# A change to a kernel

A Trainium2 kernel in raw Bass. Each change is traced through the code before it is run; then its result is given, and at the end why.

## The inputs

From the reference program:

~~~python
kernel_name = 'mk_adaln_d1_jaxref_r4_ee8f5a'
_drawn_inputs = setup_inputs
def setup_inputs(seed: int=0):
    np.random.seed(seed)
    _w = jnp.asarray
    def _L0_attn_setup():
        import jax, jax.numpy as jnp
        import numpy as np
        DIM = 256
        HEADS = 16
        HEAD_DIM = DIM // HEADS
        SCALE = float(HEAD_DIM ** (-0.25))
        ROPE_BASE = 10000.0
        def apply_rope(x):
            B, N, H, D = x.shape
            half = D // 2
            inv_freq = 1.0 / ROPE_BASE ** (jnp.arange(half, dtype=jnp.float32) / half)
            freqs = jnp.arange(N, dtype=jnp.float32)[:, None] * inv_freq[None, :]
            cos = jnp.cos(freqs)[None, :, None, :].astype(x.dtype)
            sin = jnp.sin(freqs)[None, :, None, :].astype(x.dtype)
            x1, x2 = (x[..., :half], x[..., half:])
            return jnp.concatenate([x1 * cos - x2 * sin, x1 * sin + x2 * cos], axis=-1)
        key = jax.random.key(seed)
        k1, k2, k3 = jax.random.split(key, 3)
        x = jax.random.normal(k1, (4, 1024, DIM), dtype=jnp.float32)
        w_qkv = jax.random.normal(k2, (DIM, 3 * DIM), dtype=jnp.float32) * 0.02
        w_out = jax.random.normal(k3, (DIM, DIM), dtype=jnp.float32) * 0.02
        return {'x': x, 'w_qkv': w_qkv, 'w_out': w_out}
    _L0_attn_in = _L0_attn_setup()
    def _L0_ffn_setup():
        import jax, jax.numpy as jnp
        import numpy as np
        B, S, D, H, E = (2, 512, 256, 1024, 8)
        key = jax.random.key(seed)
        k0, k1, k2, k3 = jax.random.split(key, 4)
        x = jax.random.normal(k0, (B, S, D), dtype=jnp.float32)
        router_w = jax.random.normal(k1, (E, D), dtype=jnp.float32) * 0.02
        w1 = jax.random.normal(k2, (E, D, H), dtype=jnp.float32) * 0.02
        w2 = jax.random.normal(k3, (E, H, D), dtype=jnp.float32) * 0.02
        return {'x': x, 'router_w': router_w, 'w1': w1, 'w2': w2}
    _L0_ffn_in = _L0_ffn_setup()
    _L0_c = _w((lambda *s: np.random.randn(*s).astype(np.float32) * 0.05)(8, 256))
    _L0_wmod = _w((lambda *s: np.random.randn(*s).astype(np.float32) * 0.05)(256, 6 * 256) * 256 ** (-0.5))
    _d = {'L0_attn_x': _L0_attn_in['x'], 'L0_attn_w_qkv': _L0_attn_in['w_qkv'], 'L0_attn_w_out': _L0_attn_in['w_out'], 'L0_ffn_router_w': _L0_ffn_in['router_w'], 'L0_ffn_w1': _L0_ffn_in['w1'], 'L0_ffn_w2': _L0_ffn_in['w2'], 'L0_c': _L0_c, 'L0_wmod': _L0_wmod}
    _x0 = _d['L0_attn_x']
    _d['L0_attn_x'] = jax.random.normal(jax.random.fold_in(jax.random.key(seed), 1), (8, 512, 256), dtype=_x0.dtype)
    del _x0
    return _d
def setup_inputs(seed=0):
    import zlib
    import numpy as np
    out = dict(_drawn_inputs(seed))
    spreads = {}
    factors = {'L0_attn_w_qkv': 8.0,
     'L0_attn_w_out': 8.0,
     'L0_ffn_router_w': 3.299,
     'L0_ffn_w1': 2.946,
     'L0_ffn_w2': 2.867,
     'L0_c': 2.839,
     'L0_wmod': 2.832}
    for name, (base, spread) in spreads.items():
        noise = np.random.default_rng([zlib.crc32(name.encode()), seed]).standard_normal(out[name].shape)
        drawn = base * np.exp(spread * noise) if base else spread * noise
        out[name] = jnp.asarray(drawn.astype(out[name].dtype))
    for name, factor in factors.items():
        out[name] = (out[name] * factor).astype(out[name].dtype)
    return out
~~~

## The kernel

This version passes the check below. Parts that the changes do not touch are left out, as marked.

~~~python
from contextlib import ExitStack
import numpy as np
import concourse.bass as bass
from concourse import mybir
ALU = mybir.AluOpType
ACT = mybir.ActivationFunctionType
# ... lines 7 to 12 stand in the diff
B, S, D = 8, 512, 256
NH, HD = 16, 16
E, H = 8, 1024
KT = D // P
MT = H // P
CPB = S // P
NC = B * CPB
T = B * S
VW = HD + 1
HG = 8
EW = KT * H
PIECE = 2 * EW // CPB
CUT = PIECE // 2
MAXB = (2 * T + E * (P - 1)) // P
# ... lines 27 to 32 stand in the diff
WS = 64.0
Q_SCALE = float(HD ** -0.25)
# ... lines 35 to 47 stand in the diff
AHEAD = 5
class At:
    def __init__(self, b, c, unroll):
# ... lines 51 to 53 left out
        self.pairs = self.b * (unroll // 2) + self.c // 2
# ... lines 55 to 60 left out
def wait(eng, sem, value, most=None):
    if isinstance(value, int):
        if most is not None:
            value = min(value, most)
        if value <= 0:
            return
    eng.wait_ge(sem, value)
def adaln_block(nc, x, w_qkv, w_out, router_w, w1, w2, c_in, wmod, rope_cos, rope_sin, out):
    ctx = ExitStack()
    with ctx:
        def sb(name, shape, dt=F32):
            return ctx.enter_context(nc.sbuf_tensor(name, shape, dt))
        def sem(name):
            return ctx.enter_context(nc.semaphore(name))
        bank = [ctx.enter_context(nc.psum_tensor(f"bank{i}", [P, 512], F32)) for i in range(3)]
        hidden = [ctx.enter_context(nc.psum_tensor(f"hidden{g}", [P, 2, 512], F32)) for g in range(2)]
        bank += [hidden[g][:, i, :] for g in range(2) for i in range(2)]
        bank.append(ctx.enter_context(nc.psum_tensor("bank7", [P, 512], F32)))
        mod_d = nc.dram_tensor("mod_rows", (B, 6 * D), F32, kind="Internal").ap()
        rows_d = nc.dram_tensor("ffn_rows", (T, 2 * D), F32, kind="Internal").ap()
        w1s = [[[sb(f"w1{part}_k{k}_{g}", [P, E * CUT], F16) for g in range(2)] for k in range(KT)]
               for part in ("hi", "lo")]
        w2s = [sb(f"w2_{j}", [P, E * 2 * CUT], F16) for j in range(MT // 2)]
        stage = sb("stage", [P, 2, PIECE])
        ident16 = sb("ident16", [P, P], F16)
# ... lines 86 to 93 stand in the diff
        wqlo = sb("wqlo", [P, KT, 3 * D], F16)
        wohi = sb("wohi", [P, KT, D], F16)
        wolo = sb("wolo", [P, KT, D], F16)
        rwhi = sb("rwhi", [P, KT, E], F16)
# ... lines 98 to 101 left out
        logits = sb("logits", [P, E, NC])
        xt = sb("xt", [P, 2 * CPB * D])
        st = sb("st", [P, 2, 6])
# ... lines 105 to 115 stand in the diff
        kst = sb("kst", [P, NH, 4, HD], F16)
# ... lines 117 to 131 stand in the diff
        tile_f = sb("tile_f", [P, NC])
        id1 = sb("id1", [P, NC])
        small = feat[:, 0:14 * NC].rearrange("p (k i) -> p k i", k=14)
        slot_i = ra[:, 0:4 * NC].bitcast(I32).rearrange("p (u k i) -> p u k i", u=2, k=2)
# ... lines 136 to 141 left out
        def halves(t):
            return t.rearrange("p (q n) -> p q n", q=2)
        xg = [t[:, q * 2 * D:(q + 1) * 2 * D] for t in (xt, stage[:, :, :].rearrange("p q n -> p (q n)"))
              for q in range(GB // 2)]
# ... lines 146 to 158 stand in the diff
        rev = sb("rev", [P, E])
        def late(t, lo, n, rows=P):
            half = t.shape[1] // 2
            return t[:, half:2 * half].bitcast(F32)[0:rows, lo:lo + n]
# ... lines 163 to 170 left out
        ident = late(w2s[3], 1024, P)
        iota_i = late(w2s[3], 1152, P).bitcast(I32)
        tile_i = late(w2s[3], 1280, NC).bitcast(I32)
        cT = late(w2s[3], 1312, KT * B).rearrange("p (k b) -> p k b", k=KT)
        gate_s = late(w1s[1][0][0], 512, D, B)
# ... lines 176 to 183 stand in the diff
        s_modb = sem("s_modb")
        s_modg = sem("s_modg")
# ... lines 186 to 188 left out
        s_row = [sem("s_row0"), sem("s_row1")]
# ... lines 190 to 259 left out
            return t.rearrange("p (m n) -> p m n", m=4)
        block = ctx.enter_context(nc.Block())
# ... lines 262 to 268 stand in the diff
        @block.vector
        def _(dve):
# ... lines 271 to 307 left out
            dve.wait_ge(s_pool, POOL_CONST)
            def stats(src, k, done):
                v.bn_stats(st[:, k, :], src).then_inc(a_[done], 1)
            def mean_var(m, k, ready, free, done):
                wait(dve, a_[ready], m.n + 1)
# ... lines 313 to 318 stand in the diff
            def modulated(m, k, dst, rows, centre, ready, done):
                wait(dve, a_[centre], m.n + 1)
                wait(dve, a_[ready], m.n + 1)
                v.scalar_tensor_tensor(out=dst, in0=dst, scalar=rstd[:, k:k + 1], in1=rows[:, 0:D],
                                       op0=ALU.mult, op1=ALU.add).then_inc(a_[done], 1)
            def low(dst, src, high, done):
                v.tensor_tensor(dst, src, high, ALU.subtract).then_inc(a_[done], 1)
            def first_stats(m):
                wait(dve, s_x[m.c], 16 * (m.b + 1))
                stats(x_slot(m), 0, "st")
# ... lines 329 to 335 stand in the diff
            def first_modulated(m):
                modulated(m, 0, h[:, :], mod_a, "xc", "rs", "h")
                if isinstance(m.n, int) and m.n == 0:
                    dve.wait_ge(s_pe, PE_MOD)
                    modulation((("ga", None), ("sb", 0.0), ("cb", 1.0), ("gb", None)))
                    marks["mod"] = link.n
            def v_low(m):
                wait(dve, a_["vhi"], m.n + 1)
                v.scalar_tensor_tensor(out=v16[:, m.c, 1, :, 0:HD],
                                       in0=bank[2][:, 0:D].rearrange("p (h d) -> p h d", d=HD), scalar=1.0 / WS,
                                       in1=v16[:, m.c, 0, :, 0:HD], op0=ALU.mult, op1=ALU.subtract)\
                    .then_inc(a_["vlo"], 1)
# ... lines 348 to 385 stand in the diff
                wait(dve, a_["sth"], (CPB - 1) * m.b + m.c + 1)
                v.tensor_tensor(own(state[:, m.p, 1, :], 0), own(bank[4][:, 0:NH * VW], 0),
                                own(state[:, m.p, 0, :], 0), ALU.subtract)
                low(own(state[:, m.p, 1, :], 1), own(bank[4][:, 0:NH * VW], 1), own(state[:, m.p, 0, :], 1), "stl")
            sums = bank[7][:, 0:NH * VW].rearrange("p (h w) -> p h w", w=VW)
            def denominator(m):
                wait(dve, a_["pv1"], m.n + 1)
                v.tensor_scalar(den[:, 0, :], sums[:, :, HD], DEN_MIN, None, ALU.max).then_inc(a_["den"], 1)
            def quotient(m):
                wait(dve, a_["den"], m.n + 1)
# ... lines 396 to 402 stand in the diff
            def gated(m):
                wait(dve, a_["pj"], m.n + 1)
                wait(dve, s_out[m.p], 16 * m.pairs)
                wait(dve, s_modg, 16 * (m.b + 1))
                v.scalar_tensor_tensor(out=x1[:, m.p, :], in0=bank[2][:, 0:D], scalar=1.0 / WS,
                                       in1=mod_g[:, :], op0=ALU.mult, op1=ALU.mult).then_inc(a_["t1"], 1)
            def second_stats(m):
                wait(dve, a_["x1"], m.n + 1)
                stats(x1[:, m.p, :], 1, "st2")
            def second_centre(m):
                wait(dve, a_["mv2"], m.n + 1)
                wait(dve, a_["h2lo"], m.n)
# ... lines 415 to 417 left out
            def weights_low(m, half, done):
                wait(dve, a_["whi"], m.n + 1)
                carry(dve)
                v.scalar_tensor_tensor(out=piece(m, 1, half), in0=staged(m, half), scalar=WS,
                                       in1=piece(m, 0, half), op0=ALU.mult, op1=ALU.subtract)\
# ... lines 423 to 429 stand in the diff
                "h2": lambda m: modulated(m, 1, h2[:, :], mod_b, "xc2", "rs2", "h2"),
                "wlo": lambda m: weights_low(m, 0, "wlo"), "wlo2": lambda m: weights_low(m, 1, "wlo2")}))
# ... lines 432 to 444 left out
            top, rs, best, r1, r2, cw1, cw2 = (row(k) for k in range(7))
            m1, m2 = row(7), row(8)
            start, cnt, nblk, nblk_c, base = (small[:, k, 0:E] for k in range(9, 14))
            prob, shifted, oh1, oh2, eq, sel, tot, slots = (full(k) for k in range(8))
            lg = logits[:, :, :]
            dve.wait_ge(a_["lge"], NC)
# ... lines 451 to 549 left out
            def step_c(a):
# ... lines 551 to 565 left out
                if m.inside(MAXB):
                    wait(dve, c_["xT"], m.n + 1)
                    wait(dve, c_["hB"], m.n - 1)
                    v.tensor_copy(x16[:, m.p, :], bank[7 * m.p][:, 0:D].bitcast(F16)).then_inc(c_["xTe"], 1)
                if a.inside(MAXB):
                    for g, ready, done in ((0, "lA", "sA"), (1, "lB", "sB")):
                        wait(dve, c_[ready], a.n + 1)
                        dst = g32[:, a.p, g * 512:g * 512 + 512]
                        v.tensor_tensor(four(dst), quarters(g)[:, :, 0, :], four(h_low[g]), ALU.add)\
                            .then_inc(c_[done], 1)
                    for g, ready, done in ((0, "gA", "glA"), (1, "gB", "glB")):
                        wait(dve, c_[ready], a.n + 1)
                        wait(dve, c_["y"], a.n - 1)
                        h_ = slice(g * 512, g * 512 + 512)
                        v.tensor_tensor(glo[:, a.p, h_], g32[:, a.p, h_], ghi[:, a.p, h_], ALU.subtract)\
                            .then_inc(c_[done], 1)
            steps_c(dve, step_c)
        @block.gpsimd
        def _(pool):
            link = Chain(pool, s_pool)
            g = nc.gpsimd
            for t in (ones, before, causal):
# ... lines 588 to 603 stand in the diff
            assert link.n == POOL_CONST, link.n
            link(g.iota(tile_i[:, :], pattern=[[P, NC]], base=0, channel_multiplier=0))
            link(g.tensor_copy(tile_f[:, :], tile_i[:, :]))
            link(g.iota(tile_i[:, :], pattern=[[P, NC]], base=1, channel_multiplier=1))
# ... lines 608 to 630 stand in the diff
                wait(pool, a_["ahi"], m.n + 1)
                wait(pool, a_["aT"], m.n)
                low(a16[:, 1, :], attn[:, :], a16[:, 0, :], "alo")
            def h_low(m):
# ... lines 635 to 647 stand in the diff
            def rotated(m):
# ... lines 649 to 657 stand in the diff
                wait(pool, b_["block"], a.n + 1)
                wait(pool, b_["mm"], a.n - 1)
                for q, val in enumerate((id1[:, i].rearrange("p (k i) -> p k i", k=1).broadcast_to([P, 2, 2]),
                                         small[:, 5:7, i])):
                    last = g.tensor_tensor(b_rhs[:, a.p, :, :, q, :], b_block[:, a.p, :, :, :],
                                           val.rearrange("p k (i u) -> p k i u", u=1).broadcast_to([P, 2, 2, TB]),
                                           ALU.mult)
                last.then_inc(b_["rhs"], 1)
            steps_b(pool, two_chunks)
            pool.wait_ge(s_row[0], 16 * (NC // 2))
            pool.wait_ge(s_row[1], 16 * (NC // 2))
# ... lines 669 to 695 left out
        def _(act):
            v = nc.scalar
            def copy(out_, in_, scale=1.0):
                return v.activation(out_, in_, ACT.Copy, scale=scale)
# ... lines 700 to 702 left out
            for k in range(KT):
                copy(wqhi[:, k, :], wq_raw[k], WS).then_inc(s_act, 1)
            act.wait_ge(s_ld["wo"], 16)
            copy(wohi[:, :, :], wo_raw, WS).then_inc(s_act, 1)
            act.wait_ge(s_pool, POOL_CONST)
            def parts(t):
                return t.bitcast(F16).rearrange("p (q n) -> p q n", q=2)
            def earlier_done(m):
                prev = m.back(1)
                if prev.inside(NC) and prev.c > 0:
                    wait(act, a_["ear"], (CPB - 1) * prev.b + prev.c)
            def h_high(m):
                wait(act, a_["h"], m.n + 1)
                wait(act, a_["hT"], m.n)
                copy(h16[:, 0, :], h[:, :]).then_inc(a_["hhi"], 1)
            def h_copy(m):
                wait(act, a_["hT"], m.n + 1)
                wait(act, a_["v"], m.n)
                copy(hT[:, :, :], parts(bank[0][:, 0:D])).then_inc(a_["hTe"], 1)
            def v_high(m):
                wait(act, a_["v"], m.n + 1)
# ... lines 724 to 737 stand in the diff
                    wait(act, a_["state"], (CPB - 1) * prev.b + prev.c + 1)
                f = feat[:, :].rearrange("p (q h u d) -> p q h u d", q=2, h=NH, u=1)
                copy(qst[:, :, 0:3:2, :], f[:, 0].broadcast_to([P, NH, 2, HD]))
                copy(kst[:, :, 0:2, :], f[:, 1].broadcast_to([P, NH, 2, HD])).then_inc(a_["shi"], 1)
            def q_copy(m):
                wait(act, a_["Tq"], m.n + 1)
# ... lines 744 to 753 stand in the diff
                wait(act, a_["state"], (CPB - 1) * m.b + m.c + 1)
                earlier_done(m)
                copy(own(state[:, m.p, 0, :], 0), own(bank[4][:, 0:NH * VW], 0))
                copy(own(state[:, m.p, 0, :], 1), own(bank[4][:, 0:NH * VW], 1)).then_inc(a_["sth"], 1)
            def attention_high(m):
                wait(act, a_["at"], m.n + 1)
                wait(act, a_["aT"], m.n)
                copy(a16[:, 0, :], attn[:, :]).then_inc(a_["ahi"], 1)
            def attention_copy(m):
# ... lines 763 to 773 stand in the diff
                copy(h2T[:, :, :], parts(bank[0][:, 0:D])).then_inc(a_["h2Te"], 1)
            def logits_out(m):
                wait(act, a_["lg"], m.n + 1)
                copy(logits[:, :, bass.ds(m.n, 1)], bank[0][:, 0:E].rearrange("p (e u) -> p e u", u=1), 1.0 / WS)\
                    .then_inc(a_["lge"], 1)
            def weights_high(m):
                wait(act, s_w[m.p], 16 * (m.pairs + 1))
# ... lines 781 to 789 stand in the diff
            v.activation(flat[:, 0:256], flat[:, 256:512], ACT.Exp).then_inc(s_act, 1)
            def step_c(a):
                m = a.back(2)
                if m.inside(MAXB):
                    wait(act, c_["y"], m.n + 1)
                    wait(act, c_["yw"], m.n)
                    copy(y_low, bank[1 + m.p][:, D:2 * D]).then_inc(c_["yl"], 1)
                if a.inside(MAXB):
                    for g, ready, freed, done in ((0, "hA", "sA", "lA"), (1, "hB", "sB", "lB")):
                        wait(act, c_[ready], a.n + 1)
                        wait(act, c_[freed], a.n)
                        copy(four(h_low[g]), quarters(g)[:, :, 1, :]).then_inc(c_[done], 1)
                    for g, ready, done in ((0, "sA", "gA"), (1, "sB", "gB")):
                        h_ = slice(g * 512, g * 512 + 512)
                        wait(act, c_[ready], a.n + 1)
                        wait(act, c_["y"], a.n - 1)
                        v.activation(ghi[:, a.p, h_], g32[:, a.p, h_], ACT.Gelu, scale=1.0 / WS)
                        v.activation(g32[:, a.p, h_], g32[:, a.p, h_], ACT.Gelu, scale=1.0 / WS)\
                            .then_inc(c_[done], 1)
            steps_c(act, step_c)
        @block.tensor
        def _(pe):
# ... lines 812 to 816 left out
            pe.wait_ge(s_pool, POOL_CONST)
            pe.wait_ge(s_dve, marks["silu"])
            pe.wait_ge(s_ld["rw"], 16)
            for i, src in enumerate((c_silu, rw_raw)):
                for k in range(KT):
                    o = (i * KT + k) * B
                    last = t.transpose(bank[0][:, o:o + B], src[:, k * P:(k + 1) * P], ident[0:B, 0:B])
            last.then_inc(s_pe, 1)
            pe.wait_ge(s_dve, marks["t"])
            pe.wait_ge(s_ld["wmod"], 16 * KT * 3)
            for j in range(3):
                for k in range(KT):
                    last = t.matmul(bank[MOD_BANK[j]][0:B, :], cT[:, k, :], wmod_raw[k][j],
                                    start=(k == 0), stop=(k == KT - 1))
                if j != 1:
                    last.then_inc(s_pe, 1)
            pe.wait_ge(s_dve, marks["wo"])
            def scores(m, g):
                if g == 0:
# ... lines 836 to 850 stand in the diff
                    return
                wait(pe, a_["at"], m.n)
                wait(pe, a_["stl"], (CPB - 1) * m.b + m.c)
                for j in range(NH // 2):
                    two = slice(2 * j * VW, (2 * j + 2) * VW)
                    for i in range(2):
                        last = t.matmul(bank[7][:, two], qstT[:, j * P:(j + 1) * P], state[:, 1 - m.p, i, two],
# ... lines 858 to 874 stand in the diff
                    last = t.transpose(dst[:, :].bitcast(F16)[:, j * P:(j + 1) * P], src[:, j * P:(j + 1) * P],
                                       ident16[:, :])
                return last
            def flat3(t_):
                return t_.rearrange("p q n -> p (q n)")
            def flat4(t_):
                return t_.rearrange("p h c d -> p (h c d)")
            def product(dst, xT_, whi, wlo, n):
                for k in range(KT):
                    c_k = slice(k * P, (k + 1) * P)
                    last = mm3(dst, xT_[:, 0, c_k], xT_[:, 1, c_k], whi[:, k, n], wlo[:, k, n],
                               start=(k == 0), stop=(k == KT - 1))
                return last
            def bank_free(m, *users):
                for name, after in users:
                    u = m.back(-after)
                    if u.inside(NC):
                        wait(pe, a_[name], u.n + 1)
                        return
            def h_transpose(m):
                wait(pe, a_["hlo"], m.n + 1)
                bank_free(m, ("h2Te", -5), ("aTe", -4), ("hTe", -1))
# ... lines 897 to 927 stand in the diff
                wait(pe, a_["alo"], m.n + 1)
                bank_free(m, ("hTe", 3), ("h2Te", -2), ("aTe", -1))
                transpose_parts(bank[0], flat3(a16[:, :, :])).then_inc(a_["aT"], 1)
# ... lines 931 to 936 stand in the diff
                bank_free(m, ("lge", -1), ("aTe", 1))
                transpose_parts(bank[0], flat3(h2_16[:, m.p, :, :])).then_inc(a_["h2T"], 1)
            def router(m):
                wait(pe, a_["h2Te"], m.n + 1)
                bank_free(m, ("aTe", 2))
                product(bank[0][:, 0:E], h2T, rwhi, rwlo, slice(0, E)).then_inc(a_["lg"], 1)
# ... lines 943 to 952 left out
            def two_chunks(a):
                wait(pe, b_["place"], a.n + 1)
                wait(pe, b_["rhs"], a.n + 1)
                for j in range(4):
                    k, i = j // 2, j % 2
                    last = t.matmul(bank[7][:, 0:2 * TB], b_place[:, a.p, k, i, :],
# ... lines 959 to 975 left out
            def step_c(a):
# ... lines 977 to 983 left out
                if a.inside(MAXB):
                    e = expert[a.c]
                    wait(pe, c_["xTe"], a.n + 1)
                    for mt in range(MT):
# ... lines 988 to 991 left out
                        for k in range(KT):
# ... lines 993 to 996 left out
                            last = t.matmul(dst[:, P:2 * P], w1s[1][k][g][:, w_], both[:, 0, :],
# ... lines 998 to 1001 left out
                if m.inside(MAXB):
# ... lines 1003 to 1005 left out
                    for mt in range(MT):
# ... lines 1007 to 1012 left out
                        last = t.matmul(y[:, D:2 * D], glo[:, m.p, c_m], w2s[mt // 2][:, bass.ds(w_, D)],
# ... lines 1014 to 1116 left out
~~~

## The check

Each version is built for the chip and then run in the instruction-level simulator with its race detector on. The run must end, and the outputs must be finite and agree with the reference within bounds. A version can fail by a data race, a semaphore race, a deadlock, NaN or inf, wrong values, a read of memory that it has not written, or a refusal by the build. The simulator fills memory that was never written with NaN and refuses most reads of bytes that still belong to an earlier tile.

## Change 1, to the kernel above

~~~diff
--- before.py
+++ after.py
@@ -7,6 +7,7 @@
 AX_X = mybir.AxisListType.X
 F32 = mybir.dt.float32
 F16 = mybir.dt.float16
+BF16 = mybir.dt.bfloat16
 I32 = mybir.dt.int32
 U32 = mybir.dt.uint32
 P = 128
@@ -27,6 +28,7 @@
 UC = 8
 TB = -(-MAXB // UC) * UC
 LN_EPS = 1e-5
+MASKED = -1e30
 DEN_MIN = 1e-6
 TOP_EPS = 1e-9
 GATE_MIN = 0.25
@@ -35,13 +37,13 @@
 LAG_A = 5
 ORDER_PE = (("pv1", 3), ("h2T", 5), ("earlier", 2), ("state", 1), ("hT", 0), ("Tq", 1), ("qk", 0), ("v", 0),
             ("Tk", 1), ("pv0", 2), ("aT", 3), ("sc0", 1), ("pj", 3), ("lg", 5), ("sc1", 1))
-ORDER_DVE = (("t1", 4), ("stats", 0), ("mv", 0), ("den", 3), ("xc", 0), ("at", 3), ("h", 0), ("sloq", 1),
-             ("m1", 2), ("stl", 1), ("stats2", 4), ("mv2", 4), ("xc2", 4), ("wlo2", 1), ("rope", 0),
-             ("kTs", 1), ("vlo", 0), ("h2", 4), ("wlo", 0), ("m0", 1), ("f", 0))
-ORDER_POOL = (("x1", 4), ("rs", 0), ("slok", 1), ("hlo", 0), ("ml0", 2), ("alo", 3), ("rs2", 4), ("R", 0),
-              ("ml1", 2), ("h2lo", 4))
-ORDER_ACT = (("shi", 1), ("mh0", 2), ("ahi", 3), ("hhi", 0), ("h2Te", 5), ("sth", 1), ("hTe", 0), ("qTs", 1),
-             ("mh1", 2), ("whi", 0), ("vhi", 0), ("aTe", 3), ("exp", 0), ("h2hi", 4), ("lge", 5))
+ORDER_DVE = (("t1", 4), ("stats", 0), ("mv", 0), ("den", 3), ("ve", 0), ("at", 3), ("xc", 0), ("h", 0),
+             ("m1", 2), ("stl", 1), ("stats2", 4), ("mv2", 4), ("vlo", 0), ("ve2", 4), ("xc2", 4), ("wlo2", 1), ("rope", 0),
+             ("kTs", 1), ("h2", 4), ("wlo", 0), ("m0", 1), ("f", 0))
+ORDER_POOL = (("x1", 4), ("rs", 0), ("slo", 1), ("hlo", 0), ("rs2", 4), ("alo", 3), ("R", 0), ("h2hi", 4),
+              ("h2lo", 4))
+ORDER_ACT = (("shi", 1), ("rl1", 2), ("ahi", 3), ("hhi", 0), ("h2Te", 5), ("sth", 1), ("hTe", 0), ("qTs", 1),
+             ("whi", 0), ("vhi", 0), ("v32", 0), ("aTe", 3), ("exp", 0), ("lge", 5), ("rl0", 1))
 LAG_C = 2
 NOWHERE = 2 * T
 GB = 8
@@ -86,8 +88,8 @@
         causal = sb("causal", [P, P])
         before = sb("before", [P, P], F16)
         ones = sb("ones", [P, P], F16)
-        consts = sb("consts", [P, 2])
-        eps, minus_half = consts[:, 0:1], consts[:, 1:2]
+        ident_b = sb("ident_b", [P, P], BF16)
+        later = sb("later", [P, P], BF16)
         cos_t = sb("cos_t", [P, CPB, HD // 2])
         sin_t = sb("sin_t", [P, CPB, 2, HD // 2])
         wqhi = sb("wqhi", [P, KT, 3 * D], F16)
@@ -105,11 +107,11 @@
         mv = sb("mv", [P, 2, 2])
         var = sb("var", [P, 2])
         rstd = sb("rstd", [P, 2])
+        minus_half = sb("minus_half", [P, 1])
         h16 = sb("h16", [P, 2, D], F16)
         hT = sb("hT", [P, 2, D], F16)
         ra = sb("ra", [P, 2 * D])
         rb = sb("rb", [P, 2 * D])
-        h = rb[:, 0:D]
         feat = sb("feat", [P, 2 * D])
         v16 = sb("v16", [P, CPB, 2, NH, VW], F16)
         qst = sb("qst", [P, NH, 4, HD], F16)
@@ -117,15 +119,15 @@
         qstT = sb("qstT", [P, 8 * P], F16)
         kstT = sb("kstT", [P, 8 * P], F16)
         am = sb("am", [P, 2, 2, 4 * P])
-        amhi = sb("amhi", [P, 2, 2, 4 * P], F16)
-        amlo = sb("amlo", [P, 2, 2, 4 * P], F16)
+        room = sb("room", [P, 2, 2 * H], F16)
+        room32 = room[:, :, :].rearrange("p q n -> p (q n)").bitcast(F32)
+        v32 = room32[:, 0:CPB * NH * VW].rearrange("p (c h w) -> p c h w", c=CPB, h=NH)
+        h, attn, h2 = (room32[:, CPB * NH * VW + i * D:CPB * NH * VW + (i + 1) * D] for i in range(3))
         state = sb("state", [P, 2, 2, NH * VW], F16)
         den = sb("den", [P, 2, NH])
-        attn = ra[:, 0:D]
         a16 = sb("a16", [P, 2, D], F16)
         aT = sb("aT", [P, 2, D], F16)
         x1 = sb("x1", [P, 2, D])
-        h2 = sb("h2", [P, D])
         h2_16 = sb("h2_16", [P, 2, 2, D], F16)
         h2T = sb("h2T", [P, 2, D], F16)
         iota_f = sb("iota_f", [P, P])
@@ -146,13 +148,12 @@
         h_low = (feat[:, :], rb[:, :])
         y_low, y_sum = ra[:, 0:D], ra[:, D:2 * D]
         g32 = am[:, :, :, :].rearrange("p g o n -> p g (o n)")
-        ghi = halves(amhi[:, :, :, :].rearrange("p g o n -> p (g o n)"))
-        glo = halves(amlo[:, :, :, :].rearrange("p g o n -> p (g o n)"))
+        ghi, glo = (halves(room[:, i, :]) for i in range(2))
         x16 = qstT[:, :].rearrange("p (q n) -> p q n", q=2)
         yw = x1
         b_place = am[:, :, :, :].rearrange("p g o n -> p (g o n)")[:, 0:2 * 4 * P].rearrange(
             "p (w k i t) -> p w k i t", w=2, k=2, i=2)
-        b_block = amhi[:, :, :, :].rearrange("p g o n -> p (g o n)").bitcast(F32)[:, 0:2 * 4 * TB].rearrange(
+        b_block = room32[:, 0:2 * 4 * TB].rearrange(
             "p (w k i j) -> p w k i j", w=2, k=2, i=2)
         b_rhs = xt[:, 0:2 * 8 * TB].rearrange("p (w k i q j) -> p w k i q j", w=2, k=2, i=2, q=2)
         w_ones = rb[:, 0:E * NC]
@@ -176,8 +177,8 @@
         gate_a = late(w1s[1][0][0], 768, D, B)
         def counters(prefix, names):
             return {k: sem(prefix + k) for k in names.split()}
-        a_ = counters("a_", "st mv ve rs xc h hhi hlo hT hTe v vhi vlo qk rope R exp f shi sloq slok Tq qTs Tk kTs"
-                            " state sth stl ear sc0 m0 mh0 ml0 sc1 m1 mh1 ml1 pv0 pv1 den rec at ahi alo aT aTe pj"
+        a_ = counters("a_", "st mv ve rs xc h hhi hlo hT hTe v vhi vlo v32 qk rope R exp f shi slo Tq qTs Tk kTs"
+                            " state sth stl ear sc0 m0 rl0 sc1 m1 rl1 pv0 pv1 den rec at ahi alo aT aTe pj"
                             " t1 x1 st2 mv2 ve2 rs2 xc2 h2 h2hi h2lo h2T h2Te lg lge whi wlo wlo2")
         s_x = [sem(f"s_x{c}") for c in range(CPB)]
         s_moda = sem("s_moda")
@@ -262,7 +263,7 @@
         marks = {}
         def carry(eng):
             eng.sem_inc(s_carry, 1)
-        POOL_CONST = 16
+        POOL_CONST = 20
         ACT_EXP, ACT_W, ACT_EXP2 = 1, 4, 5
         MOD_BANK = (1, 5, 6)
         PE_T, PE_MOD_A, PE_MOD, PE_RANK, PE_TABLE = 1, 2, 3, 4, 5
@@ -313,6 +314,9 @@
                 wait(dve, a_[free], m.n)
                 carry(dve)
                 v.bn_aggr(mv[:, k, :], st[:, k, :]).then_inc(a_[done], 1)
+            def steadied(m, k, ready, done):
+                wait(dve, a_[ready], m.n + 1)
+                v.tensor_scalar(var[:, k:k + 1], mv[:, k, 1:2], LN_EPS, None, ALU.add).then_inc(a_[done], 1)
             def centred(src, k, dst, rows, done):
                 v.scalar_tensor_tensor(out=dst, in0=src, scalar=mv[:, k, 0:1], in1=rows[:, D:2 * D],
                                        op0=ALU.subtract, op1=ALU.mult).then_inc(a_[done], 1)
@@ -329,7 +333,6 @@
             def first_centre(m):
                 wait(dve, a_["mv"], m.n + 1)
                 wait(dve, a_["hlo"], m.n)
-                wait(dve, a_["f"], m.n)
                 if m.c == 0:
                     wait(dve, s_moda, 16 * (m.b + 1))
                 centred(x_slot(m), 0, h[:, :], mod_a, "xc")
@@ -348,38 +351,31 @@
             def rope(m):
                 wait(dve, a_["qk"], m.n + 1)
                 wait(dve, a_["exp"], m.n)
-                wait(dve, a_["alo"], m.n - 2)
+                wait(dve, a_["f"], m.n)
                 half_d = HD // 2
                 qk = bank[1][:, :].rearrange("p (h o d) -> p h o d", o=2, d=half_d)
                 rbv = rb[:, :].rearrange("p (h o d) -> p h o d", o=2, d=half_d)
                 v.tensor_tensor(ra[:, :].rearrange("p (h d) -> p h d", d=half_d),
                                 bank[1][:, :].rearrange("p (h d) -> p h d", d=half_d),
                                 cos_t[:, m.c:m.c + 1, :].broadcast_to([P, 4 * NH, half_d]), ALU.mult)
-                for o in range(2):
-                    last = v.tensor_tensor(rbv[:, :, o, :], qk[:, :, 1 - o, :],
-                                           sin_t[:, m.c, o:o + 1, :].broadcast_to([P, 2 * NH, half_d]), ALU.mult)
-                last.then_inc(a_["rope"], 1)
+                v.tensor_tensor(rbv, qk[:, :, ::-1, :],
+                                sin_t[:, m.c:m.c + 1, :, :].broadcast_to([P, 2 * NH, 2, half_d]), ALU.mult)\
+                    .then_inc(a_["rope"], 1)
             def features(m):
                 wait(dve, a_["exp"], m.n + 1)
                 v.scalar_tensor_tensor(out=feat[:, :], in0=feat[:, :], scalar=1.0, in1=rb[:, :],
                                        op0=ALU.min, op1=ALU.add).then_inc(a_["f"], 1)
-            def q_low(m):
-                wait(dve, a_["shi"], m.n + 1)
-                f = feat[:, 0:D].rearrange("p (h u d) -> p h u d", h=NH, u=1)
-                low(qst[:, :, 1:4:2, :], f.broadcast_to([P, NH, 2, HD]), qst[:, :, 0:3:2, :], "sloq")
             def k_copy(m):
                 wait(dve, a_["Tk"], m.n + 1)
                 wait(dve, a_["sc1"], m.n)
                 v.tensor_copy(kstT[:, :], bank[6][:, :].bitcast(F16)).then_inc(a_["kTs"], 1)
             def mask(m, g):
                 wait(dve, a_[f"sc{g}"], m.n + 1)
-                wait(dve, a_[f"ml{g}"], m.n)
-                for odd in range(2):
-                    last = v.tensor_tensor(am[:, g, odd, :].rearrange("p (h t) -> p h t", t=P),
-                                           bank[5 + odd][:, :].rearrange("p (h t) -> p h t", t=P),
-                                           causal[:, :].rearrange("p (u t) -> p u t", u=1).broadcast_to([P, 4, P]),
-                                           ALU.mult)
-                last.then_inc(a_[f"m{g}"], 1)
+                wait(dve, a_[f"pv{g}"], m.n)
+                v.tensor_tensor(am[:, g, 0, :].rearrange("p (h t) -> p h t", t=P),
+                                bank[5][:, :].rearrange("p (h t) -> p h t", t=P),
+                                causal[:, :].rearrange("p (u t) -> p u t", u=1).broadcast_to([P, 4, P]),
+                                ALU.mult).then_inc(a_[f"m{g}"], 1)
             def state_low(m):
                 if m.c == CPB - 1:
                     return
@@ -396,7 +392,6 @@
                 v.reciprocal(den[:, 1, :], den[:, 0, :]).then_inc(a_["rec"], 1)
                 wait(dve, a_["rec"], m.n + 1)
                 wait(dve, a_["alo"], m.n)
-                wait(dve, a_["exp"], m.n + 3, NC)
                 v.tensor_tensor(attn[:, :].rearrange("p (h d) -> p h d", d=HD), sums[:, :, 0:HD],
                                 den[:, 1, :].rearrange("p (h u) -> p h u", u=1).broadcast_to([P, NH, HD]),
                                 ALU.mult).then_inc(a_["at"], 1)
@@ -423,7 +418,9 @@
                     .then_inc(a_[done], 1)
             steps_a(dve, steps_of(ORDER_DVE, {
                 "stats": first_stats, "mv": lambda m: mean_var(m, 0, "st", "h", "mv"), "xc": first_centre,
-                "h": first_modulated, "vlo": v_low, "rope": rope, "f": features, "sloq": q_low, "kTs": k_copy,
+                "ve": lambda m: steadied(m, 0, "mv", "ve"),
+                "ve2": lambda m: steadied(m, 1, "mv2", "ve2"),
+                "h": first_modulated, "vlo": v_low, "rope": rope, "f": features, "kTs": k_copy,
                 "m0": lambda m: mask(m, 0), "m1": lambda m: mask(m, 1), "stl": state_low,
                 "den": denominator, "at": quotient, "t1": gated, "stats2": second_stats,
                 "mv2": lambda m: mean_var(m, 1, "st2", "h2", "mv2"), "xc2": second_centre,
@@ -588,16 +585,18 @@
                 link(g.memset(t[:, :], 1.0))
             link(g.memset(ident16[:, :], 0.0))
             link(g.memset(ident[:, :], 0.0))
-            link(g.memset(eps[:, :], LN_EPS))
+            link(g.memset(ident_b[:, :], 0.0))
+            link(g.memset(later[:, :], 0.0))
             link(g.memset(minus_half[:, :], -0.5))
+            link(g.memset(v32[:, :, :, HD:VW], 1.0))
             link(g.memset(v16[:, :, 0, :, HD:VW], 1.0))
             link(g.memset(v16[:, :, 1, :, HD:VW], 0.0))
             link(g.memset(state[:, :, :, :], 0.0))
-            for t in (ident, ident16):
+            for t in (ident, ident16, ident_b):
                 link(g.affine_select(out=t[:, :], in_=t[:, :], compare_op=ALU.not_equal, fill=1.0, base=0,
                                      pattern=[[-1, P]], channel_multiplier=1))
-            for t, base in ((causal, 0), (before, -1)):
-                link(g.affine_select(out=t[:, :], in_=t[:, :], compare_op=ALU.is_ge, fill=0.0, base=base,
+            for t, base, fill in ((causal, 0, 0.0), (before, -1, 0.0), (later, 0, MASKED)):
+                link(g.affine_select(out=t[:, :], in_=t[:, :], compare_op=ALU.is_ge, fill=fill, base=base,
                                      pattern=[[1, P]], channel_multiplier=-1))
             link(g.iota(iota_i[:, :], pattern=[[1, P]], base=0, channel_multiplier=0))
             link(g.tensor_copy(iota_f[:, :], iota_i[:, :]))
@@ -608,23 +607,10 @@
             link(g.tensor_copy(id1[:, :], tile_i[:, :]))
             link(g.iota(iota_i[:, 0:E], pattern=[[-1, E]], base=E, channel_multiplier=0))
             link(g.tensor_copy(rev[:, :], iota_i[:, 0:E]))
-            def root(k, ready, mid, done, count):
-                wait(pool, ready, count)
-                g.tensor_tensor(var[:, k:k + 1], mv[:, k, 1:2], eps[:, :], ALU.add).then_inc(mid, 1)
-                wait(pool, mid, count)
-                g.tensor_tensor(rstd[:, k:k + 1], var[:, k:k + 1], minus_half[:, :], ALU.pow)\
-                    .then_inc(done, 1)
-            def scores_low(m, group):
-                wait(pool, a_[f"mh{group}"], m.n + 1)
-                wait(pool, a_[f"pv{group}"], m.n)
-                g.tensor_tensor(amlo[:, group, :, :], am[:, group, :, :], amhi[:, group, :, :], ALU.subtract)\
-                    .then_inc(a_[f"ml{group}"], 1)
-            def first_root(m):
-                wait(pool, a_["h"], m.n)
-                root(0, a_["mv"], a_["ve"], a_["rs"], m.n + 1)
-            def second_root(m):
-                wait(pool, a_["h2"], m.n)
-                root(1, a_["mv2"], a_["ve2"], a_["rs2"], m.n + 1)
+            def root(m, k, ready, free, done):
+                wait(pool, a_[ready], m.n + 1)
+                wait(pool, a_[free], m.n)
+                g.tensor_tensor(rstd[:, k:k + 1], var[:, k:k + 1], minus_half[:, :], ALU.pow).then_inc(a_[done], 1)
             def low(dst, src, high, done):
                 g.tensor_tensor(dst, src, high, ALU.subtract).then_inc(a_[done], 1)
             def attention_low(m):
@@ -635,13 +621,20 @@
                 wait(pool, a_["hhi"], m.n + 1)
                 wait(pool, a_["hT"], m.n)
                 low(h16[:, 1, :], h[:, :], h16[:, 0, :], "hlo")
+            def h2_high(m):
+                wait(pool, a_["h2"], m.n + 1)
+                wait(pool, s_row[m.p], 16 * m.pairs)
+                wait(pool, a_["h2T"], m.n - 1)
+                g.tensor_copy(h2_16[:, m.p, 0, :], h2[:, :]).then_inc(a_["h2hi"], 1)
             def h2_low(m):
                 wait(pool, a_["h2hi"], m.n + 1)
                 low(h2_16[:, m.p, 1, :], h2[:, :], h2_16[:, m.p, 0, :], "h2lo")
-            def k_low(m):
+            def stack_low(m):
                 wait(pool, a_["shi"], m.n + 1)
-                f = feat[:, D:2 * D].rearrange("p (h u d) -> p h u d", h=NH, u=1)
-                low(kst[:, :, 2:4, :], f.broadcast_to([P, NH, 2, HD]), kst[:, :, 0:2, :], "slok")
+                f = feat[:, :].rearrange("p (q h u d) -> p q h u d", q=2, h=NH, u=1)
+                g.tensor_tensor(qst[:, :, 1:4:2, :], f[:, 0].broadcast_to([P, NH, 2, HD]), qst[:, :, 0:3:2, :],
+                                ALU.subtract)
+                low(kst[:, :, 2:4, :], f[:, 1].broadcast_to([P, NH, 2, HD]), kst[:, :, 0:2, :], "slo")
             def residual(m):
                 wait(pool, a_["t1"], m.n + 1)
                 g.tensor_tensor(x1[:, m.p, :], x1[:, m.p, :], x_slot(m), ALU.add).then_inc(a_["x1"], 1)
@@ -649,9 +642,9 @@
                 wait(pool, a_["rope"], m.n + 1)
                 g.tensor_tensor(ra[:, :], ra[:, :], rb[:, :], ALU.add).then_inc(a_["R"], 1)
             steps_a(pool, steps_of(ORDER_POOL, {
-                "rs": first_root, "hlo": h_low, "slok": k_low, "R": rotated, "ml0": lambda m: scores_low(m, 0),
-                "ml1": lambda m: scores_low(m, 1), "alo": attention_low, "x1": residual, "rs2": second_root,
-                "h2lo": h2_low}))
+                "rs": lambda m: root(m, 0, "ve", "h", "rs"), "rs2": lambda m: root(m, 1, "ve2", "h2", "rs2"),
+                "hlo": h_low, "slo": stack_low, "R": rotated, "alo": attention_low, "x1": residual,
+                "h2hi": h2_high, "h2lo": h2_low}))
             pool.wait_ge(s_dve, marks["block_e"])
             def two_chunks(a):
                 i = bass.ds(2 * a.n, 2)
@@ -724,14 +717,19 @@
                 wait(act, a_["pv1"], m.n - CPB + 1)
                 copy(v16[:, m.c, 0, :, 0:HD], bank[2][:, 0:D].rearrange("p (h d) -> p h d", d=HD), 1.0 / WS)\
                     .then_inc(a_["vhi"], 1)
-            def relu_exp(m):
+            def v_whole(m):
+                wait(act, a_["v"], m.n + 1)
+                wait(act, a_["pv1"], m.n - CPB + 1)
+                copy(v32[:, m.c, :, 0:HD], bank[2][:, 0:D].rearrange("p (h d) -> p h d", d=HD), 1.0 / WS)\
+                    .then_inc(a_["v32"], 1)
+            def exponential(m):
                 wait(act, a_["R"], m.n + 1)
-                wait(act, a_["sloq"], m.n)
-                wait(act, a_["slok"], m.n)
+                wait(act, a_["slo"], m.n)
                 v.activation(rb[:, :], ra[:, :], ACT.Relu)
                 v.activation(feat[:, :], ra[:, :], ACT.Exp).then_inc(a_["exp"], 1)
             def stack_high(m):
                 wait(act, a_["f"], m.n + 1)
+                wait(act, a_["Tq"], m.n)
                 wait(act, a_["Tk"], m.n)
                 prev = m.back(1)
                 if prev.inside(NC) and prev.c < CPB - 1:
@@ -744,10 +742,10 @@
                 wait(act, a_["sc1"], m.n)
                 earlier_done(m)
                 copy(qstT[:, :], bank[3][:, :].bitcast(F16)).then_inc(a_["qTs"], 1)
-            def scores_high(m, g):
-                wait(act, a_[f"m{g}"], m.n + 1)
+            def unmasked(m, g):
+                wait(act, a_[f"sc{g}"], m.n + 1)
                 wait(act, a_[f"pv{g}"], m.n)
-                copy(amhi[:, g, :, :], am[:, g, :, :]).then_inc(a_[f"mh{g}"], 1)
+                v.activation(am[:, g, 1, :], bank[6][:, :], ACT.Relu).then_inc(a_[f"rl{g}"], 1)
             def state_high(m):
                 if m.c == CPB - 1:
                     return
@@ -763,11 +761,6 @@
                 wait(act, a_["aT"], m.n + 1)
                 wait(act, a_["pj"], m.n)
                 copy(aT[:, :, :], parts(bank[0][:, 0:D])).then_inc(a_["aTe"], 1)
-            def h2_high(m):
-                wait(act, a_["h2"], m.n + 1)
-                wait(act, s_row[m.p], 16 * m.pairs)
-                wait(act, a_["h2T"], m.n - 1)
-                copy(h2_16[:, m.p, 0, :], h2[:, :]).then_inc(a_["h2hi"], 1)
             def h2_copy(m):
                 wait(act, a_["h2T"], m.n + 1)
                 wait(act, a_["lg"], m.n)
@@ -781,9 +774,9 @@
                 copy(piece(m, 0, 0), staged(m, 0), WS)
                 copy(piece(m, 0, 1), staged(m, 1), WS).then_inc(a_["whi"], 1)
             steps_a(act, steps_of(ORDER_ACT, {
-                "hhi": h_high, "hTe": h_copy, "vhi": v_high, "exp": relu_exp, "shi": stack_high, "qTs": q_copy,
-                "mh0": lambda m: scores_high(m, 0), "mh1": lambda m: scores_high(m, 1), "sth": state_high,
-                "ahi": attention_high, "aTe": attention_copy, "h2hi": h2_high, "h2Te": h2_copy,
+                "hhi": h_high, "hTe": h_copy, "vhi": v_high, "v32": v_whole, "exp": exponential, "shi": stack_high, "qTs": q_copy,
+                "rl0": lambda m: unmasked(m, 0), "rl1": lambda m: unmasked(m, 1), "sth": state_high,
+                "ahi": attention_high, "aTe": attention_copy, "h2Te": h2_copy,
                 "lge": logits_out, "whi": weights_high}))
             act.wait_ge(s_dve, marks["shift"])
             flat = stage[:, :, :].rearrange("p q n -> p (q n)")
@@ -836,15 +829,20 @@
                     wait(pe, a_["qTs"], m.n + 1)
                     wait(pe, a_["kTs"], m.n + 1)
                     wait(pe, a_["m1"], m.n)
+                    wait(pe, a_["rl1"], m.n)
                 else:
                     wait(pe, a_["m0"], m.n + 1)
+                    wait(pe, a_["rl0"], m.n + 1)
+                t.matmul(bank[6][:, :].rearrange("p (h t) -> p h t", t=P), ident_b[:, :],
+                         later[:, :].rearrange("p (u t) -> p u t", u=1).broadcast_to([P, 4, P]),
+                         start=True, stop=False, skip_group_check=True)
                 for h_ in range(HG * g, HG * g + HG):
                     j, odd = h_ // 2, h_ % 2
                     rows = slice(64 * odd, 64 * odd + 64)
                     cols = slice(j * P, j * P + P)
                     o = (j % 4) * P
                     last = t.matmul(bank[5 + odd][:, o:o + P], kstT[rows, cols], qstT[rows, cols],
-                                    start=True, stop=True)
+                                    start=(odd == 0), stop=True, skip_group_check=True)
                 last.then_inc(a_[f"sc{g}"], 1)
             def earlier(m):
                 if m.c == 0:
@@ -858,17 +856,15 @@
                                         start=(j == i == 0), stop=False, skip_group_check=True)
                 last.then_inc(a_["ear"], 1)
             def attend(m, g):
-                wait(pe, a_[f"ml{g}"], m.n + 1)
+                wait(pe, a_[f"m{g}"], m.n + 1)
+                wait(pe, a_[f"rl{g}"], m.n + 1)
                 if g == 0:
                     wait(pe, a_["at"], m.n)
+                    wait(pe, a_["v32"], m.n + 1)
                 for h_ in range(HG * g, HG * g + HG):
                     o = bank[7][:, h_ * VW:(h_ + 1) * VW]
-                    q = slice(h_ // 2 % 4 * P, (h_ // 2 % 4 + 1) * P)
-                    hi, lo = amhi[:, g, h_ % 2, q], amlo[:, g, h_ % 2, q]
-                    vhi, vlo = v16[:, m.c, 0, h_, :], v16[:, m.c, 1, h_, :]
-                    t.matmul(o, hi, vhi, start=(m.c == 0), stop=False, skip_group_check=True)
-                    t.matmul(o, hi, vlo, start=False, stop=False, skip_group_check=True)
-                    last = t.matmul(o, lo, vhi, start=False, stop=True, skip_group_check=True)
+                    last = t.matmul(o, am[:, g, h_ % 2, h_ // 2 % 4 * P:(h_ // 2 % 4 + 1) * P], v32[:, m.c, h_, :],
+                                    start=(m.c == 0), stop=True, skip_group_check=True)
                 last.then_inc(a_[f"pv{g}"], 1)
             def transpose_parts(dst, src, n=2 * KT):
                 for j in range(n):
@@ -897,31 +893,31 @@
                 transpose_parts(bank[0], flat3(h16[:, :, :])).then_inc(a_["hT"], 1)
             def v_product(m):
                 bank_free(m, ("t1", -4), ("vlo", -1))
+                bank_free(m, ("t1", -4), ("v32", -1))
                 product(bank[2][:, 0:D], hT, wqhi, wqlo, slice(2 * D, 3 * D)).then_inc(a_["v"], 1)
             def qk_product(m):
                 wait(pe, a_["hTe"], m.n + 1)
                 wait(pe, a_["rope"], m.n)
                 product(bank[1][:, :], hT, wqhi, wqlo, slice(0, 2 * D)).then_inc(a_["qk"], 1)
             def q_transpose(m):
-                wait(pe, a_["sloq"], m.n + 1)
+                wait(pe, a_["slo"], m.n + 1)
                 wait(pe, a_["qTs"], m.n)
                 transpose_parts(bank[3], flat4(qst[:, :, :, :]), 8).then_inc(a_["Tq"], 1)
             def k_transpose(m):
-                wait(pe, a_["slok"], m.n + 1)
-                wait(pe, a_["m1"], m.n)
+                wait(pe, a_["slo"], m.n + 1)
+                wait(pe, a_["rl1"], m.n)
                 transpose_parts(bank[6], flat4(kst[:, :, :, :]), 8).then_inc(a_["Tk"], 1)
             def state_product(m):
                 if m.c == CPB - 1:
                     return
-                wait(pe, a_["slok"], m.n + 1)
+                wait(pe, a_["slo"], m.n + 1)
                 wait(pe, a_["vlo"], m.n + 1)
                 wait(pe, a_["stl"], (CPB - 1) * m.b + m.c)
                 for j in range(NH // 2):
                     two = slice(2 * j, 2 * j + 2)
                     o = bank[4][:, two.start * VW:two.stop * VW]
-                    k_ = kst[:, two, :, :].rearrange("p h c d -> p (h c d)")
                     for i in range(2):
-                        last = t.matmul(o, k_, v16[:, m.c, i, two, :].rearrange("p h w -> p (h w)"),
+                        last = t.matmul(o, flat4(kst[:, two, :, :]), v16[:, m.c, i, two, :].rearrange("p h w -> p (h w)"),
                                         start=(m.c == j == i == 0), stop=(i == 1), skip_group_check=True)
                 last.then_inc(a_["state"], 1)
             def a_transpose(m):
@@ -931,6 +927,7 @@
             def projection(m):
                 wait(pe, a_["aTe"], m.n + 1)
                 bank_free(m, ("vlo", 3), ("t1", -1))
+                bank_free(m, ("v32", 3), ("t1", -1))
                 product(bank[2][:, 0:D], aT, wohi, wolo, slice(0, D)).then_inc(a_["pj"], 1)
             def h2_transpose(m):
                 wait(pe, a_["h2lo"], m.n + 1)
~~~

### Trace

1. The diff, hunk by hunk:
   - Constants: `BF16`, `MASKED`. The `ORDER_DVE`, `ORDER_POOL` and `ORDER_ACT` tables are rearranged (`ve`, `ve2`, `v32`, `rl0`, `rl1`, `slo` in; `sloq`, `slok`, `mh*`, `ml*` out).
   - Buffers: `ident_b`, `later`, `minus_half` and `room` in; `consts`, `amhi`, `amlo` and the separate `h2` out. `v32`, `h`, `attn`, `h2`, `ghi`, `glo` and `b_block` now view `room`.
   - Semaphores: `v32`, `slo`, `rl0`, `rl1` in, six out. `POOL_CONST` becomes 20.
   - DVE: `steadied`; waits of `first_centre`, `rope` and `quotient`; one reversed multiply; `mask` on bank 5 only.
   - Pool: constants, `root` reduced to the power, `stack_low`, `h2_high`.
   - ACT: `v_whole`, `unmasked` on bank 6.
   - PE: a mask matmul into bank 6, fp32 `attend`, doubled `bank_free` calls for bank 2, renamed waits.

2. Layout of `room`. `[P, 2, 2*H]` F16 is 4096 halves, or 2048 fp32. `v32` takes 4*16*17 = 1088; `h` is 1088..1343, `attn` 1344..1599, `h2` 1600..1855. All are disjoint and inside. MAXB = 9208 // 128 = 71 and TB = 72, so `b_block` needs 576 words. `room[:, i, :]` has 2048 halves, and `halves` gives `[P, 2, 1024]`, as `ghi`/`glo` need. Bytes per partition: 9224 leave (amhi and amlo 8192, h2 1024, consts 8) and 8708 arrive (room 8192, ident_b and later 512, minus_half 4), so the space shrinks.

3. Pool constant count: three memsets of ones, `ident16`, `ident`, `ident_b`, `later`, `minus_half`, `v32`, two on `v16`, `state` = 12. Three identity selects make 15, three triangular selects 18, iota and copy 20. `assert link.n == POOL_CONST` holds. The ones column of `v32` is therefore written before PE or ACT pass `s_pool`.

4. Does the additive mask equal `causal`? `later` starts at 0 and keeps 0 where t - s >= 0, else takes -1e30. That is the region `causal` zeroes. The matmul `ident_b.T @ later` is finite: 0 times -1e30 is a zero. It has `start=True` over all 512 columns of bank 6, so every `has_written` bit there is set. The odd heads use `start=(odd == 0)`, which is False, and so add, by the accumulate rule on the Trainium skill's PSUM page. Even heads have True in bank 5, whose clears harm nothing because each region gets one matmul. Relu removes about -1e30 and leaves positive scores: each feature is min(exp, 1) + relu, so q·k is positive. Both operands of the mask matmul are BF16 and its output is 512 fp32 in one bank.

5. Who may still be reading bank 6 when it is overwritten? At g = 0, `wait(pe, a_["kTs"], m.n + 1)` covers the DVE copy of the transposes. At g = 1, `rl0` at m.n + 1 covers ACT. The next `k_transpose` waits `rl1` at m.n, the last ACT read. Bank 5 has `m1` at m.n and `m0` at m.n + 1. For chunk 0 the modulation reads of banks 5 and 6 on DVE precede `rope` and `f`, and `Tk` follows `f` through `shi` and `slo`.

6. The `am` slots: DVE writes odd = 0 after `pv{g}` at m.n, and ACT writes odd = 1 after the same count. `attend` waits both `m{g}` and `rl{g}` at m.n + 1. Its operands are both fp32 (`am`, `v32`), as with the modulation matmul. At c = 0 each head is one matmul with `start=True` on its own 17 columns, and at c > 0 all add to the sums of `earlier`. `at` at m.n protects bank 7.

7. `v32` reuse: chunk 4 writes slot 0 after `pv1` at 4 - 4 + 1 = 1, so chunk 0 is done, `pv0` included, since matmuls complete in order. `v16` is now read only by `state_product`, which PE issues two trips before `pv1` of the same chunk, so the old wait still covers it.

8. Bank 2 now has another reader, ACT `v_whole`. `bank_free` returns at its first inside user. For `v_product` at chunk 2, the second call waits `v32` of chunk 1. At chunk 10 it waits `t1` of chunk 6, and `projection` of 6 waited for `vlo` and `v32` of chunk 9. At the end, `pj` of chunk 29 finds 32 outside and waits `t1` of 28; `pj` of 28 had waited `v32` of 31. Closed at all three places.

9. Removed waits. `first_centre` lost `f` because `h` left `rb`; `rope` gained `wait(dve, a_["f"], m.n)` for `rb`. It lost `alo` and `quotient` lost `exp` because `attn` left `ra`. `h` and `h2` are guarded by `hlo` and `h2lo`, `attn` by `alo`. Pool's `h2_high` carries over all three ACT waits, including `s_row` and `h2T`.

10. `var`: can `ve` of chunk n overwrite what Pool reads for n - 1? `mean_var` waits `h` at m.n, and `h` of n - 1 waited for `rs`. `h2`/`rs2` do the same for k = 1. `rstd` has the `free` wait.

11. `stack_low` puts an increment only on its second instruction. Each Q7 core finishes its share of the first before starting the second, and completion needs all eight, so `slo` covers both writes. Each reads `feat` and the high parts from `shi`, not the other's output. `stack_high` now waits both `Tq` and `Tk`, so neither stack is rewritten early. `exp` waits `slo` before rewriting `feat`.

12. Is there a cycle in trip t? Pool `rs2` (t-4) waits DVE `ve2`, which follows `vlo` (t), which needs ACT `vhi` and PE `v` (t). PE reaches `v` after `state`, `hT`, `Tq` and `qk`, needing `slo`, `hlo` and `hTe`; Pool issues `slo` and `hlo` before `rs2`. Only later does PE need `alo`. `sc1` (t-1) is last on PE and needs `m0` and ACT's last entry `rl0`, which need `sc0` only; before `rl0`, `exp` needs `R`, after `rope`, after `qk`, and `lge` needs `lg`, earlier on PE. `pv0` (t-2) needs `rl0` from trip t-1. No cycle appears.

13. The merged rope multiply: `qk[:, :, ::-1, :]`, `rbv` and the sine are all `[P, 32, 2, 8]`, with three free dimensions, and element o reads 1 - o as the loop did. Only one tensor input is in PSUM. The Trainium skill does not say how the builder takes a reversed slice, and the arithmetic and bounds are right.

14. Phase change: DVE waits `lge` at NC before building tables. The last `lg` comes after the last `pv1` on PE and depends on the last `h2lo`, so `room` and `am` are free for `b_block`, `b_place` and later `ghi`/`glo`. Uses in omitted lines of removed names cannot be checked.

15. Weighing: no printed line leads to a failure. The riskiest new access is the bank 6 sequence of mask matmul, accumulation and ACT Relu, closed by `rl0`/`rl1` in `scores` and `rl1` in `k_transpose`. The reversed slice and unseen name uses are the remaining doubt. The forecast is a pass.

Verdict before the run: it passes the check (chance of passing: 83 in 100).

### Result

The version failed with a data race.

~~~text
PsumBankConflict: PSUM bank conflict (core 0): DVE READ(bank2) and the earlier Activation READ(bank2) both use PSUM bank 2, partitions 0-31, and nothing orders them: the earlier instruction is Activation instruction #10 and engine DVE is only synchronized with Activation instructions through #9.
Prior Instruction I-3098 : ACT Activation wait:S[a_v]>=1 out=[dt.float32@room_set:[[2048, 128], [17, 16], [1, 16]]] in=[dt.float32@bank2_set:[[512, 128], [1, 256]], 0, 0.015625, 0] func=ActivationFunctionType.Copy  update:S[a_v32]++1
Current Instruction I-118 : DVE TensorScalarPtr wait:S[a_vhi]>=1 out=[dt.float16@v16_set+272:[[2176, 128], [17, 16], [1, 16]]] in=[dt.float32@bank2_set:[[512, 128], [1, 256]], 0.015625, dt.float16@v16_set:[[2176, 128], [17, 16], [1, 16]]] op0=AluOpType.mult reverse0=False op1=AluOpType.subtract reverse1=False apply_transpose=False is_tensor_scalar_addr=False is_scalar_tensor_tensor=True is_tensor_tensor_scan=False negate_second_output=False  update:S[a_vlo]++1
  F
~~~

## Trying a fix

The two reads named are Activation #10, `v_whole`, which copies `bank[2]` into `v32` after `a_v` >= 1, and the DVE instruction of `v_low`, which reads the same bank after `a_vhi` >= 1. `v_high` is the ACT instruction just before `v_whole`, so `vhi` synchronizes DVE only through #9. The change put the second ACT read behind the increment that hands the bank to DVE. Step 8 guards PE writes with `v32`, but two engines' reads of one bank and quadrant collide too, as the Trainium skill's PSUM page says. A repair can order `v_low` after `v_whole`: `wait(dve, a_["v32"], m.n + 1)`. The wait on `vhi` stays for the high part that `v_low` subtracts. Banks 5 and 6 show no such pair: `mask` now reads only 5 and `unmasked` only 6.

~~~diff
--- before.py
+++ after.py
@@ -345,4 +345,5 @@
             def v_low(m):
                 wait(dve, a_["vhi"], m.n + 1)
+                wait(dve, a_["v32"], m.n + 1)
                 v.scalar_tensor_tensor(out=v16[:, m.c, 1, :, 0:HD],
                                        in0=bank[2][:, 0:D].rearrange("p (h d) -> p h d", d=HD), scalar=1.0 / WS,
~~~

DVE now reads bank 2 only after both ACT copies. The next `v32` increment needs the next `v`, which waits for `vlo`, so the new wait is not overrun. No cycle arises: `v32` follows `vhi` at once in `ORDER_ACT` and has the same two waits, neither of which needs this chunk's `vlo`. No buffer or count changes. The doubt left is a fault hidden behind this one, in the bank 6 mask or the reversed slice. Chance of passing: 84 in 100.

The patched version passed the check.

The pass confirms that making `v_low` wait for `v32` removes the reported pair, and it showed no second fault; the patched version was not run on a chip. The patch cures the fault and gives up only the overlap of DVE's read with ACT's second copy. The retained `vhi` wait is redundant, as `v32` comes later on the same FIFO queue. DVE also reads bank 6, in `k_copy`, but `kTs` and the `scores` waits order that read before `unmasked`.

## Why change 1 failed

The deciding rule is on the Trainium skill's PSUM page: two different engines may not access one bank × quadrant at once, reads against reads included. Before the change `v_high` was ACT's only read of the `v` result, so its own count protected `v_low`. That page measures such overlaps on a chip as raising `PSUM_COLLISION`, with colliding readers mostly getting wrong data; this kernel was not run on one.

The trace in hindsight. Step 8 went wrong. It opened with "Bank 2 now has another reader, ACT `v_whole`", then tested only PE's overwrites through `bank_free` and ended "Closed at all three places". It never set `v_whole` beside the printed `v_low`, although `ORDER_ACT` prints `("vhi", 0), ("v32", 0)`. With the read-against-read rule, the race can be found from the printed code.

Step 15 named bank 6 as the riskiest access and missed bank 2, so its "no printed line leads to a failure" is false.

Two smaller statements were also inexact, without bearing on the failure. Step 7 said that `v16` is read only by `state_product`, but `v_low` reads its high part too. The cover holds: `v_high` of chunk m + 4 needs that chunk's `v`, which waits for `t1` of chunk m and so for `pj` of chunk m, and PE issues that `pj` behind a `vlo` no earlier than that of chunk m. Step 12 said that `m0` and `rl0` need `sc0` only, but both also wait for `pv0` at m.n, which PE issues before `sc0` in the same trip, so no cycle follows.

To carry over. When a change adds a PSUM read on one engine, list every other engine's access to that bank in the same 32-partition quadrants, reads included, and check that each is ordered against the new instruction itself, and not just against an earlier one on the same queue.
